# A change to a kernel

A Trainium2 kernel in raw Bass. Each change is traced through the code before it is run; then its result is given, and at the end why.

## The inputs

From the reference program:

~~~python
kernel_name = 'mk_vit_tower_postln_d2_tok_img768_r4_590d81'
~~~

The reference program's inputs, by name, type and shape:

~~~text
x: float32 [32, 96, 96, 3]
L0_tok_W_proj: float32 [768, 192]
L0_tok_b_proj: float32 [192]
L0_tok_cls_token: float32 [1, 1, 192]
L0_tok_pos_embedding: float32 [37, 192]
L0_attn_U_Q: float32 [96, 192]
L0_attn_V_Q: float32 [192, 96]
L0_attn_U_K: float32 [96, 192]
L0_attn_V_K: float32 [192, 96]
L0_attn_U_V: float32 [96, 192]
L0_attn_V_V: float32 [192, 96]
L0_attn_bias_q: float32 [192]
L0_attn_bias_k: float32 [192]
L0_attn_bias_v: float32 [192]
L0_attn_M_U: float32 [16, 64]
L0_attn_M_V: float32 [64, 16]
L0_ffn_slots: float32 [64, 192]
L0_ffn_scale: float32 [64]
L0_ffn_fc1_weight: float32 [64, 192, 768]
L0_ffn_fc1_bias: float32 [64, 768]
L0_ffn_fc2_weight: float32 [64, 768, 192]
L0_ffn_fc2_bias: float32 [64, 192]
L0_ffn_norm_weight: float32 [192]
L1_attn_Wq: float32 [192, 384]
L1_attn_Wk: float32 [192, 384]
L1_attn_Wv: float32 [192, 192]
L1_attn_lambda_p: float32 [12, 1, 1]
L1_attn_Wo: float32 [192, 192]
L1_attn_bo: float32 [192]
L1_ffn_P: float32 [8, 192, 16]
L1_ffn_C: float32 [8, 64, 16]
L1_ffn_W1: float32 [8, 64, 16, 32]
L1_ffn_b1: float32 [8, 64, 32]
L1_ffn_W2: float32 [8, 64, 32, 16]
L1_ffn_b2: float32 [8, 64, 16]
L1_ffn_G1: float32 [128, 64]
L1_ffn_g1b: float32 [64]
L1_ffn_G2: float32 [64, 192]
L1_ffn_g2b: float32 [192]
~~~

## The kernel

This version passes the check below. Parts that the changes do not touch are left out, as marked.

~~~python
from contextlib import ExitStack
import concourse.bass as bass
from concourse import mybir
B, T, D = 32, 37, 192
NPATCH = T - 1
PD = 768
PC = PD // 128
NH, HD = 12, 16
HH = NH // 2
FH = D // 2
R0 = 96
RM = 64
SLOTS = 64
# ... lines 14 to 16 left out
QP = 4
QB = 2 * QP
QUADS = PAIRS // QP
QT = QB * T
ROWS = 64 + T
GS = 4
GROUPS = SLOTS // GS
TOK = B * T
SEG, SR, SM, SH, SK, SG = 8, 16, 64, 32, 4, 64
CH = SM * SH // 128
TC = 396
TP = 3 * TC
TT = 10
TZ = TT * 128
PARTS = 3
# ... lines 32 to 35 left out
WORK = 12400
def tower(nc, io):
# ... lines 38 to 42 left out
    ds = bass.ds
    def spread(ap, axis, n):
        ap = ap.unsqueeze(axis)
        shape = list(ap.shape)
        shape[axis] = n
        return ap.to_broadcast(shape)
    def nth(step, per, n):
        return step * per + n
    def settle(eng, s, value):
        eng.wait_ge(s, value)
        eng.sem_inc(s_settled, 1)
    with ExitStack() as ctx:
# ... lines 55 to 60 left out
        TALL, SHORT = GS * HID, GS * HID // 2
        FC2 = HC * GS * D
        KH, ZW = 2 * QB * HH * T, SEG * TP // 2
        W1_WORDS = SEG * SM * SH // 2
        W1_AT = PARTS * 4 * TZ // 2 + ZW + 2 * 128 + 2 * SG + D
        early = sb("early", [128, PC * QB * T + PC * D + KH + 2 * SLOTS * B])
        stream = sb("stream", [128, W1_AT + W1_WORDS])
        def tenant(home, rows, at, shape, dt=f32):
            n = 1
            for x in shape:
                n *= x
            words = n // (2 if dt == bf16 else 1)
            ap = home[0:rows, at:at + words]
            if dt != f32:
                ap = ap.bitcast(dt)
            names = "abcde"[:len(shape)]
            kw = {c: x for c, x in zip(names, shape)}
            return ap.rearrange(f"p ({' '.join(names)}) -> p {' '.join(names)}", **kw)
        class Tenants:
            def __init__(self, home, at=0):
                self.home, self.at = home, at
            def __call__(self, shape, dt=f32):
                ap = tenant(self.home, shape[0], self.at, shape[1:], dt)
# ... lines 84 to 86 left out
                self.at += n // (2 if dt == bf16 else 1)
                assert self.at <= self.home.shape[1], (self.at, self.home.shape)
                return ap
        patches = tenant(early, 128, 0, [PC, QB, T])
# ... lines 91 to 97 stand in the diff
        fc2 = tenant(stream, 128, 2 * (TALL + SHORT), [2, HC, GS, D])
        fc1_b = tenant(stream, GS, 2 * (TALL + SHORT + FC2), [2, HID])
        k_heads1 = tenant(stream, FH, 12 * D, [2, 2, QB, HH, T])
        w1s = tenant(stream, ZR, W1_AT, [SEG, SM * SH], bf16)
# ... lines 102 to 106 left out
        gate_parts = tenant(stream, 128, 0, [PARTS, 4, TZ], bf16)
        zs = tenant(stream, ZR, PARTS * 4 * TZ // 2, [SEG, TP], bf16)
        ws = tenant(early, PARTS * 32, 0, [2 * SEG, TP], bf16)
# ... lines 110 to 117 left out
        prep = Tenants(early, PC * QB * T + PC * D + KH)
# ... lines 119 to 143 left out
        slots_t = sb("slots_t", [FH, 2, SLOTS])
        slot_sel = sb("slot_sel", [GS, 128])
# ... lines 146 to 149 left out
        work = sb("work", [128, WORK])
        w = Tenants(work)
        v_blk = w([128, QB, HH, 2 * (HD + 1)])
# ... lines 153 to 166 left out
        shared = w.at
        H_STRIDE = 64
        h_t = w([FH, 2, QB, H_STRIDE])
        q_t = w([FH, 2, 2, QB * T])
        sq = attn2
        shifted = w([128, 2, NH, T])
        probs_t = w([128, 2, HH, ROWS])
        tok_t = w([FH, QP, 2, ROWS])
# ... lines 175 to 181 stand in the diff
        dw2 = r([128, QP, T])
        disp = r([128, QP, SLOTS])
        ce = r([128, QP, SLOTS])
        de = r([128, QP, T])
        cw = sb("cw", [128, QP, 2 * SLOTS])
        w = Tenants(work, shared)
        tall_ring = w([128, 2, GS * B])
        short_ring = w([128, 2, GS * B])
# ... lines 190 to 192 left out
        moe_end = w.at
        w = Tenants(work)
        w2 = w([128, CH, SEG, 32])
        unit_at = w.at
        act_out = w([128, 4, 416])
        gated = w([128, 8, 416])
        unit_end = w.at
        z = w([128, TZ])
        mlp_out = w([128, 2, 416])
        left_a = w([128, SEG * SM])
        gate_t = w([128, SEG * SM])
# ... lines 204 to 207 left out
        w = Tenants(work, unit_at)
        z_parts = w([128, PARTS, TP], bf16)
        z_left = tenant(work, 128, unit_end + TZ, [TP])
        scored_b = w([128, 2, SEG, SM + SK])
        gate_e_b = w([128, SEG * SM])
        gate_b = w([128, SEG * SM])
        left_b = w([128, SEG * SM])
# ... lines 215 to 217 left out
        gate_sum_b = w([128, 2, SEG])
        assert w.at <= unit_end
        w = Tenants(early)
        scored_c = w([128, 2, SEG, SM + SK])
        gate_e_c = w([128, SEG * SM])
        gate_c = w([128, SEG * SM])
        left_c = w([128, SEG * SM])
        top8_c = w([128, SEG, 8])
        top4_c = w([128, SEG, 8])
        top_e_c = w([128, SEG, SK])
        gate_sum_c = w([128, 2, SEG])
        scored = [tenant(rowc[:, :, :].rearrange("p a d -> p (a d)"), 128, 0, [2, SEG, SM + SK]), scored_b, scored_c]
        gate_e = [tenant(cw[:, :, :].rearrange("p j s -> p (j s)"), 128, 0, [SEG * SM]), gate_e_b, gate_e_c]
        gate = [tenant(early, 128, SEG * TP + SEG * SM, [SEG * SM]), gate_b, gate_c]
        gate_left = [left_a, left_b, left_c]
        top8, top4 = [top8_a, top8_b, top8_c], [top4_a, top4_b, top4_c]
        top_e, gate_sum = [top_e_a, top_e_b, top_e_c], [gate_sum_a, gate_sum_b, gate_sum_c]
        w = Tenants(early)
        y2 = w([128, PAIRS, D])
        x3_t = w([FH, 2, B, T])
        comb_r = w([128, QP, ROWS])
        P = ctx.enter_context(nc.psum_tensor("P", [128, 8, 512], f32))
# ... lines 240 to 251 left out
        s_consts = sem("s_consts_set")
# ... lines 253 to 265 left out
        s_xp = sem("s_xn_pairs")
# ... lines 267 to 286 left out
        def pe_turn(pe, L, it, src, ready, per, past=0):
            for j in range(QP):
                pe.wait_ge(ready, nth(it, per, past * per + j + 1))
                for kc in range(2):
                    at = ((j % 2) * 2 + kc) * 128
# ... lines 292 to 295 left out
        def take_turned(eng, copy, L, it, g, dst):
            eng.wait_ge(L["h_turned"], nth(it, 2, g + 1))
            src = P[0:FH, 4 + g, :].rearrange("p (j k e r) -> p j k e r", j=2, k=2, e=2)
            for j in range(2):
                copy(dst[:, :, 4 * g + 2 * j:4 * g + 2 * j + 2, 0:T], src[:, j, :, :, 0:T]).then_inc(L["h_t"], 1)
        def pe_qk(pe, L, it, which, w_q, w_k):
            pe.wait_ge(L["h_t"], nth(it, QP, QP))
            for m in which:
                for w, at, made in ((w_q, 4 * m, "q_made"), (w_k, 4 * m + 2, "k_made")):
                    for mc in range(2):
# ... lines 306 to 308 left out
                        mm.then_inc(L[made], 1)
# ... lines 310 to 366 left out
        def pe_attention(pe, L, it, maps, k_heads, after_first=None, before_turn=None, beside_mix=None):
# ... lines 368 to 403 left out
        def dve_v(dve, L, it, maps, bias):
            for half in range(2):
                dve.wait_ge(L["v_made"], nth(it, 2, half + 1))
                for e in range(2):
                    rows = slice(64 * e, 64 * e + T)
                    src = P[rows, v_bank(maps) + half, 0:4 * FH].rearrange("p (b h d) -> p b h d", b=4, d=HD)
                    dst = v_blk[rows, 4 * half:4 * half + 4, :, e * (HD + 1):e * (HD + 1) + HD]
# ... lines 411 to 416 left out
        def dve_softmax(dve, L, it, maps, u):
# ... lines 418 to 423 left out
            dve.tensor_tensor(shifted[0:ROWS, u % 2, :, :], src, spread(row_max[0:ROWS, u % 2, :], 2, T),
                              ALU.subtract).then_inc(L["shifted"], 1)
# ... lines 426 to 435 left out
        def act_attention(act, L, it, maps, after_first=None):
# ... lines 437 to 444 left out
        def dve_norm(dve, L, it, maps, u):
# ... lines 446 to 461 left out
            dve.tensor_tensor(out, o[:, :, 0:HD], spread(by, 2, HD), ALU.mult).then_inc(L["normed"], 1)
            if m:
                dve.wait_ge(L["normed"], nth(it, U, u + 1))
                dve.tensor_tensor(attn[0:ROWS, j, :], attn[0:ROWS, j, :], attn2[0:ROWS, j % 2, :],
                                  ALU.subtract).then_inc(L["mapped"], 1)
        def dve_attention(dve, L, it, maps, between=None):
# ... lines 468 to 475 left out
        def pe_turn_rows(pe, it, src, ready, turned, bank):
            for j in range(QP):
                pe.wait_ge(ready, nth(it, QP, j + 1))
                for kc in range(2):
                    at = ((j % 2) * 2 + kc) * ROWS
# ... lines 481 to 499 left out
        def ln_scale(dve, L, it, src, dst):
            dve.wait_ge(L["rstd"], nth(it, 1, 1))
            for j in range(QP):
                dve.tensor_scalar(dst[0:ROWS, j, :], src[0:ROWS, j, :], mv[0:ROWS, j, 0:1], rstd[0:ROWS, j:j + 1],
                                  ALU.subtract, ALU.mult).then_inc(L["h_out"], 1)
# ... lines 505 to 558 left out
        s_zc = sem("s_z_taken")
        s_zp = sem("s_z_split_steps")
# ... lines 561 to 576 left out
        s_g0 = sem("s_gate_first_part")
        s_g1 = sem("s_gate_second_part")
        s_g2 = sem("s_gate_third_part")
        s_gl = sem("s_gate_rest")
        s_ws = sem("s_gate_parts_stacked")
# ... lines 582 to 604 left out
        def moe_sync(sp):
# ... lines 606 to 609 left out
            def gather(groups, at, to):
                for u in range(2):
                    sp.wait_ge(s_yd[u], 16 + 16 * (groups // 2))
                for e in range(2):
                    sp.dma_start(y2[64 * e + at:64 * e + to, :, :],
                                 y_dram.rearrange("s (p e) d -> e s p d", e=2)[e, at:to]).then_inc(s_y2, 16)
# ... lines 616 to 624 left out
            for dst, name in ((w_q1, "w_q1"), (w_k1, "w_k1"), (w_v1, "w_v1"), (w_o1, "w_o1")):
                sp.dma_start(dst, io[name]).then_inc(s_late, 16)
# ... lines 627 to 630 left out
            for dst, name in ((z_proj, "z_proj"), (out1_w, "out1_w"), (out2_w, "out2_w"),
                              (score_w, "score_w")):
                sp.dma_start(dst, io[name]).then_inc(s_late2, 16)
            sp.wait_ge(s_split_out, 16 * 5)
            w1v = w1_dram.rearrange("n (s r) c -> n r s c", r=SR)
            for k, part in enumerate((0, 0, 0, 1, 1, 2)):
                sp.dma_start(w1s[SR * k:SR * (k + 1), :, :], w1v[part]).then_inc(s_w1s, 16)
            b1v = b1_dram.rearrange("n (o s a) c -> n o s (a c)", o=1, s=SEG)
            for part in range(PARTS):
                sp.dma_start(w1s[6 * SR + part:6 * SR + part + 1, :, :], b1v[part]).then_inc(s_w1s, 16)
        def moe_pe(pe):
            def first(it, u):
# ... lines 643 to 654 left out
                for n in range(2):
                    for j in range(GS):
                        mm = pe.matmul(P[32 * j:32 * j + B, 2 * u + n, 0:HID // 2], short_ring[:, u, B * j:B * (j + 1)],
                                       fc1_short[:, u, j % 2, n * (HID // 2):(n + 1) * (HID // 2)],
                                       start=False, stop=True, skip_group_check=True)
                mm.then_inc(s_hid, 1)
            def second(it, u):
# ... lines 662 to 667 left out
                pe.matmul(P[:, 6 + u, 0:D], slot_sel[:, :], fc2_b[:, u, :],
                          start=True, stop=False, skip_group_check=True)
                pe.wait_ge(s_ht, nth(it, 2, u + 1))
                for c in range(HC):
                    for j in range(GS):
                        mm = pe.matmul(P[32 * j:32 * j + B, 6 + u, 0:D], hidden_t[:, u, c, B * j:B * (j + 1)],
                                       fc2[:, u, c, j, :], start=False, stop=(c == HC - 1), skip_group_check=True)
# ... lines 675 to 684 left out
        def moe_act(act):
            act.wait_ge(s_yt, 2 + 2 * QUADS)
            def stage(it, u):
                act.copy(tall_ring[:, u, :],
# ... lines 689 to 695 stand in the diff
                act.activation(hidden[:, u, :, :], P[:, 2 * u:2 * u + 2, 0:HID // 2], ACT.Gelu).then_inc(s_act, 1)
            stage(0, 0)
            stage(0, 1)
# ... lines 699 to 713 left out
        def split_pool(pool):
            def parts(rows, cols, out, base):
                src, left = split_in[0:rows, 0:cols], split_left[0:rows, 0:cols]
                pool.tensor_copy(out[:, 0, :], src).then_inc(s_split, 1)
                pool.wait_ge(s_split, base + 1)
                pool.tensor_tensor(left, src, out[:, 0, :], ALU.subtract).then_inc(s_split, 1)
# ... lines 720 to 722 left out
                pool.tensor_tensor(out[:, 2, :], left, out[:, 1, :], ALU.subtract).then_inc(s_split, 1)
# ... lines 724 to 740 left out
            for n in range(2):
                pool.dma_start(split_in[0:PARTS * 32, :], io["gate_sel"][:, n]).then_inc(s_split_in, 16)
                pool.wait_ge(s_split_in, 16 * (7 + n))
                pool.tensor_copy(gate_sel[:, 4 * n:4 * n + 4, :].rearrange("p c m -> p (c m)"),
                                 split_in[0:PARTS * 32, :]).then_inc(s_split, 1)
# ... lines 746 to 752 left out
        def l1_pe(pe):
            def combine(quad, j):
                pe.wait_ge(s_cr, nth(quad, 1, 1))
                pe.matmul(P[0:ROWS, 2 + j % 2, MIX:MIX + D], comb_r[:, j, :],
                          y2[:, ds(quad * QP + j, 1), :].rearrange("p a d -> p (a d)"),
                          start=True, stop=True, skip_group_check=True).then_inc(s_mix, 1)
            def turn_x3(quad):
                for j in range(QP):
                    pe.wait_ge(LO["h_out"], nth(quad, QP, j + 1))
                    for kc in range(2):
                        at = ((j % 2) * 2 + kc) * 128
# ... lines 764 to 798 left out
        def l1_dve(dve):
            def combined(quad, j):
                dve.wait_ge(s_mix, nth(quad, QP, j + 1))
                dve.tensor_tensor(xn[0:ROWS, j:j + 1, :], P[0:ROWS, 2 + j % 2, MIX:MIX + D].unsqueeze(1),
                                  h1_all[0:ROWS, ds(quad * QP + j, 1), :], ALU.add).then_inc(L0["resid"], 1)
# ... lines 804 to 843 left out
        def take_x3(eng, copy, quad, g):
            eng.wait_ge(LO["h_turned"], nth(quad, 2, g + 1))
            src = P[0:FH, 4 + g, :].rearrange("p (j k e r) -> p j k e r", j=2, k=2, e=2)
            for j in range(2):
                copy(x3_t[:, :, ds(quad * QB + (4 * g + 2 * j), 2), :], src[:, j, :, :, 0:T]).then_inc(LO["h_t"], 1)
# ... lines 849 to 862 left out
        def l1_pool(pool):
            def stage(quad):
                pool.tensor_copy(comb_r[:, :, :], combine_all[:, ds(quad * QP, QP), :]).then_inc(s_cr, 1)
            def step(it, first, last):
# ... lines 867 to 872 left out
                pool.tensor_tensor(h3_all[0:ROWS, ds(it * QP, QP), :], h_out[0:ROWS, :, :],
                                   spread(rowc[0:ROWS, 5, :], 1, QP), ALU.add).then_inc(s_h3, 1)
# ... lines 875 to 882 left out
        def prep_pe(pe):
# ... lines 884 to 899 left out
            for kc in range(2):
                pe.transpose(P[0:FH, 5, kc * SLOTS:(kc + 1) * SLOTS], slot_dir[:, kc * FH:(kc + 1) * FH],
                             ident[0:SLOTS, 0:SLOTS])
# ... lines 903 to 905 left out
        def prep_dve(dve):
            dve.memset(P[:, :, :], 0.0).then_inc(s_psum0, 1)
            dve.memset(negh[:, :], -0.5).then_inc(s_consts, 1)
# ... lines 909 to 915 stand in the diff
            dve.wait_ge(s_small, SMALL)
            dve.tensor_reduce(pair_rows[:, :], ident[:, :].rearrange("p (q a) -> p a q", a=2), AX,
                              ALU.add).then_inc(s_prep_misc, 1)
            dve.tensor_tensor(embed_add[:, :], rowc[:, 0, :], rowc[:, 1, :], ALU.add).then_inc(s_prep_misc, 1)
            dve.tensor_tensor(bias_km[:, :, :], spread(bias_qk[:, 1, :], 2, HH), spread(hmask[:, :], 1, 2),
# ... lines 921 to 937 left out
            dve.tensor_copy(embed_add_t[:, :, :], P[0:FH, 5, 128:128 + 2 * T].rearrange("p (k t) -> p k t", k=2)).then_inc(s_prep_misc, 1)
            dve.memset(h_t[:, :, :, :], 0.0).then_inc(s_prep_misc, 1)
            dve.tensor_copy(slots_t[:, :, :], P[0:FH, 5, 0:2 * SLOTS].rearrange("p (k s) -> p k s", k=2)).then_inc(s_prep_misc, 1)
# ... lines 941 to 947 stand in the diff
        def embed(pe, q):
            pe.wait_ge(s_patches, 16 * (q + 1))
            for mc in range(2):
                embed_half(pe, q, mc)
        def embed_half(pe, q, mc):
            for c in range(PC):
                mm = pe.matmul(P[0:FH, embed_bank(q, mc), 0:QT], w_patch[:, c, mc * FH:(mc + 1) * FH],
                               patches[:, c, :, :], start=(c == 0), stop=(c == PC - 1))
            mm.then_inc(s_emb, 1)
        def embed_bank(q, mc):
# ... lines 958 to 964 stand in the diff
                    pe.wait_ge(L0["normed"], QP * q)
                pe_qk(pe, L0, q, (0,), w_q0, w_k0)
                if q >= 1:
# ... lines 968 to 978 left out
            def tok_rows(q):
                for j in range(QP):
                    pe.wait_ge(s_tok, QP * q + j + 1)
                    for kc in range(2):
                        at = ((j % 2) * 2 + kc) * ROWS
                        mm = pe.transpose(P[0:FH, 3 + 3 * (j // 2), at:at + ROWS], tok[0:ROWS, j, kc * FH:(kc + 1) * FH],
# ... lines 985 to 987 left out
            def logits(q):
                for j in range(QP):
                    pe.wait_ge(s_tokt, 2 * q + j // 2 + 1)
                    for kc in range(2):
# ... lines 992 to 1003 stand in the diff
                for j in range(QP):
                    for e in range(2):
                        r = slice(64 * e, 64 * e + SLOTS)
                        mm = pe.matmul(P[64 * e:64 * e + T, 3, j * SLOTS:(j + 1) * SLOTS], dw[r, j, :], ident[r, r],
                                       start=True, stop=True, skip_group_check=True)
# ... lines 1009 to 1012 left out
            def slot_inputs(q):
                pe.wait_ge(s_dt, q + 1)
                pe.wait_ge(s_xp, q + 1)
# ... lines 1016 to 1018 left out
                for e in range(2):
                    rows = slice(64 * e, 64 * e + T)
                    for j in range(QP):
# ... lines 1022 to 1032 stand in the diff
                    pe.wait_ge(s_patches, 16 * (q + 1))
                    pe.wait_ge(L0["v_ready"], 4 * q)
                    if q >= 2:
                        pe.wait_ge(s_tokt, 2 * (q - 1))
# ... lines 1037 to 1078 left out
        def crossed(row):
            return row.rearrange("t (r k) -> t k r", k=2)
        def by_half(row):
            return row.rearrange("t (k r) -> t k r", k=2)
# ... lines 1083 to 1089 stand in the diff
        def h_first(q):
            return h1_all[:, q * QP:(q + 1) * QP, :]
        def l0_dve(dve):
            dve.wait_ge(s_prep_misc, PREP_MISC)
            def embedded(q, mc):
# ... lines 1095 to 1098 left out
                dve.tensor_tensor(h_t[:, mc, :, 0:T], P[0:FH, embed_bank(q, mc), 0:QT].rearrange("p (b t) -> p b t", t=T),
                                  spread(embed_add_t[:, mc, :], 1, QB), ALU.add).then_inc(L0["h_t"], 2)
# ... lines 1101 to 1103 left out
            def shares(q):
                lg = P[0:ROWS, 7, 0:QP * SLOTS].rearrange("p (j s) -> p j s", j=QP)
                lt = P[:, 7, QP * SLOTS:QP * SLOTS + QP * T].rearrange("p (j t) -> p j t", j=QP)
                dve.wait_ge(s_lg, q + 1)
                dve.wait_ge(s_lt, q + 1)
                dve.tensor_reduce(rmx[0:ROWS, 0, :], lg, AX, ALU.max).then_inc(s_cd, 1)
                dve.tensor_reduce(rmx[:, 3, :], lt, AX, ALU.max).then_inc(s_cd, 1)
                dve.wait_ge(s_cd, 11 * q + 1)
                dve.tensor_tensor(cw2[0:ROWS, :, :], lg, spread(rmx[0:ROWS, 0, :], 2, SLOTS), ALU.subtract).then_inc(s_cd, 1)
                dve.wait_ge(s_cd, 11 * q + 2)
                dve.tensor_tensor(dw2[:, :, :], lt, spread(rmx[:, 3, :], 2, T), ALU.subtract).then_inc(s_cd, 1)
            def weights(q):
# ... lines 1116 to 1132 left out
                dve.tensor_tensor(dw[:, :, :], de[:, :, :], spread(rmx[:, 5, :], 2, T), ALU.mult).then_inc(s_cd, 1)
            def dispatch(q):
# ... lines 1135 to 1137 left out
                dve.tensor_copy(disp[0:ROWS, :, :], P[0:ROWS, 3, 0:QP * SLOTS].rearrange("p (j s) -> p j s", j=QP)).then_inc(s_dt, 1)
            def mixed(q, j):
# ... lines 1140 to 1152 left out
                dve.scalar_tensor_tensor(crossed(x[0:ROWS, j, :]), by_half(attn[0:ROWS, j, :]), mv[0:ROWS, j, 0:1],
                                         by_half(rowc[0:ROWS, 2, :]), ALU.subtract, ALU.mult).then_inc(s_xw, 1)
# ... lines 1155 to 1174 left out
            for q in range(QUADS):
# ... lines 1176 to 1179 left out
                if q:
                    shares(q - 1)
# ... lines 1182 to 1197 left out
            shares(QUADS - 1)
            weights(QUADS - 1)
            dispatch(QUADS - 1)
            dve.wait_ge(s_y, 2 * QUADS - 1)
# ... lines 1202 to 1208 stand in the diff
                    act.wait_ge(L0["h_turned"], 2 * q + g + 1)
                    act.copy(h_first(q)[0:ROWS, 2 * g:2 * g + 2, :].rearrange("p j d -> p (j d)"),
                             P[0:ROWS, 4 + g, 0:2 * D]).then_inc(s_hin, 1)
            def rows(q):
                for g in range(2):
                    act.wait_ge(s_tokp, 2 * q + g + 1)
                    act.copy(tok_t[:, 2 * g:2 * g + 2, :, :].rearrange("p j k t -> p (j k t)"),
# ... lines 1216 to 1221 left out
            def combine_rows(q):
                act.wait_ge(s_cp, q + 1)
                act.copy(combine_all[:, q * QP:(q + 1) * QP, :],
                         P[:, 7, 0:QP * ROWS].rearrange("p (j t) -> p j t", j=QP)).then_inc(s_ct, 1)
            def slot_rows(q):
                if q + 1 < QUADS:
                    act.wait_ge(s_y, 2 * q + 1)
                    take_y(act.copy, q, 0)
                act.wait_ge(s_y, 2 * q + 2)
                take_y(act.copy, q, 1)
            front(0)
            for q in range(QUADS):
                act_exp(act, L0, q, 1, 0)
                if q:
                    rows(q - 1)
# ... lines 1237 to 1250 left out
            rows(QUADS - 1)
# ... lines 1252 to 1254 left out
        def l0_pool(pool):
            for q in range(QUADS):
# ... lines 1257 to 1262 left out
                pool.tensor_tensor(norms[0:ROWS, 2:4, :], norms[0:ROWS, 0:2, :], spread(negh[0:ROWS, :], 1, 2),
# ... lines 1264 to 1273 left out
                for j in range(QP):
                    pool.tensor_scalar(h1_all[0:ROWS, q * QP + j, :], attn[0:ROWS, j, :], mv[0:ROWS, j, 0:1],
                                       norms[0:ROWS, 2, j:j + 1], ALU.subtract, ALU.mult).then_inc(L0["h_out"], 1)
# ... lines 1277 to 1284 stand in the diff
            sp.sem_inc(s_yt, 2)
            sp.sem_inc(LO["h_t"], QP)
            for u in range(2):
                sp.sem_inc(s_yd[u], 16)
            for dst, name in SMALL_LOADS:
                sp.dma_start(dst[:], io[name]).then_inc(s_small, 16)
            moe_sync_first(sp)
            for q in range(1, QUADS):
# ... lines 1293 to 1299 stand in the diff
        AHEAD = 2
        STACKED = 16 * 4 * PARTS
        FIRST = 3
        WIDE = [384, 384, 416]
        FROM = [0, 384, 768]
        def part_of(c):
            return slice(FROM[c], FROM[c] + WIDE[c])
        PRODUCTS = [(0, 0), (0, 1), (1, 0), (0, 2), (1, 1), (2, 0)]
        BEGINS = {3: 0, 4: 24, 5: 74, 6: 98, 7: NU + 18, 8: NU + 42, 9: NU + 74}
        def beside(n, at):
            for t, begin in BEGINS.items():
                if n == begin + at:
                    return t
        def kit(t):
            return t if t < FIRST else 0
        def score_bank(t):
            return 3 + t if t < FIRST else gate_bank(t)
        def gate_bank(t):
            return (6, 7, 3)[t] if t < FIRST else 7 if t in (3, 4, 7, 8) else 6
        def mlp_sync(sp):
# ... lines 1320 to 1322 left out
            sp.wait_ge(s_zp, SPLIT)
            sp.dma_start(z_dram.rearrange("n p t -> p n t"), z_parts[:, :, :]).then_inc(s_zd, 16)
            sp.wait_ge(s_zd, 16)
            zv = z_dram.rearrange("n (s r) t -> n r s t", r=SR)
            for k, part in enumerate((0, 1, 2, 0, 1, 0)):
                sp.dma_start(zs[SR * k:SR * (k + 1), :, :], zv[part]).then_inc(s_zs, 16)
            for n in range(3):
# ... lines 1330 to 1342 stand in the diff
            pe.wait_ge(LO["h_t"], QP + QP * QUADS)
            pe.wait_ge(s_late2, 16 * 4)
            for n, (at, cols) in enumerate(CHUNKS):
                for kc in range(2):
                    mm = pe.matmul(P[:, n, 0:cols], z_proj[:, kc, :],
                                   x3_t[:, kc, :, :].rearrange("p b t -> p (b t)")[:, at:at + cols],
                                   start=(kc == 0), stop=(kc == 1))
                mm.then_inc(s_z, 1)
            def scores(t):
                if t < FIRST:
                    pe.wait_ge(s_zc, min(3, -(-(t + 1) * 128 // TC)))
                elif t in (4, 6, 8):
                    pe.wait_ge(s_gq, t - FIRST)
# ... lines 1356 to 1369 left out
            def hidden_rows(n):
# ... lines 1371 to 1374 left out
                pe.matmul(P[:, n % 3, 0:WIDE[c]], w1s[:, seg, (hh * (CH // 2) + i) * 128:(hh * (CH // 2) + i + 1) * 128],
                          zs[:, seg, part_of(c)], start=True, stop=True).then_inc(s_u1, 1)
            def gate_rows(n):
                c, sq, hh, i, j = UNITS[n]
                if n % NU == 0:
                    pe.wait_ge(s_ws, (c + 1) * STACKED)
# ... lines 1381 to 1395 left out
            def expert_out(n):
# ... lines 1397 to 1399 left out
                pe.matmul(P[32 * j:32 * j + 32, 6 + sq, 0:WIDE[c]], w2[:, hh * (CH // 2) + i, seg, :], gated[:, n % 8, 0:WIDE[c]],
                          start=False, stop=(hh == 1 and i == CH // 2 - 1), skip_group_check=True).then_inc(s_u2, 1)
# ... lines 1402 to 1437 left out
        def mlp_act(act):
            act.wait_ge(LO["h_out"], QP * QUADS)
            for n, (at, cols) in enumerate(CHUNKS):
                act.wait_ge(s_z, n + 1)
                act.copy(z[:, at:at + cols], P[:, n, 0:cols]).then_inc(s_zc, 1)
            act.wait_ge(s_h3, QUADS)
            act.wait_ge(s_zb, 1)
            def take_scores(t):
                act.wait_ge(s_sc, t + 1)
                if t >= FIRST:
                    act.wait_ge(s_rp, t)
                    act.wait_ge(s_sh, t)
                act.copy(scored[kit(t)][:, 0, :, 0:SM],
                         P[:, score_bank(t), :].rearrange("p (s m) -> p s m", m=SM)).then_inc(s_sr, 1)
# ... lines 1452 to 1457 left out
            def first_part(t):
                act.wait_ge(s_gt, t + 1)
                act.copy(gate_parts[:, 0, :, columns(t)],
                         P[:, gate_bank(t), :].rearrange("p (s t) -> p s t", s=4)).then_inc(s_g0, 1)
            def second_part(t):
                act.wait_ge(s_gl, t + 1)
                act.copy(gate_parts[:, 1, :, columns(t)],
                         gate_left[kit(t)][:, :].rearrange("p (s t) -> p s t", s=4)).then_inc(s_g1, 1)
            def take_gates(t):
                act.wait_ge(s_gt, t + 1)
                act.wait_ge(s_g2, t)
                act.copy(gate_t[:, :], P[:, gate_bank(t), :]).then_inc(s_gq, 1)
            def take_sum(c, sq):
                act.wait_ge(s_u2, c * NU + (sq + 1) * (NU // 2))
                act.copy(mlp_out[:, sq, 0:WIDE[c]], P[:, 6 + sq, 0:WIDE[c]]).then_inc(s_ac, 1)
            def out_rows(c):
                act.wait_ge(s_o1, c + 1)
                act.activation(out_t[:, part_of(c)], P[0:SG, 7, 0:WIDE[c]], ACT.Gelu_apprx_tanh,
# ... lines 1476 to 1486 stand in the diff
                first_part(t)
                second_part(t)
            act.wait_ge(s_g2, FIRST)
            for n in range(3 * NU):
# ... lines 1491 to 1493 left out
                cols = WIDE[n // NU]
                act.activation(act_out[:, n % 4, 0:cols], P[:, n % 3, 0:cols], ACT.Gelu_apprx_tanh).then_inc(s_ua, 1)
# ... lines 1496 to 1512 left out
        def mlp_dve(dve):
            dve.wait_ge(LO["h_out"], QP * QUADS)
            dve.memset(z[:, TOK:TZ], 0.0).then_inc(s_zb, 1)
            dve.wait_ge(LO["h_t"], QP + QP * QUADS)
            dve.wait_ge(s_h3, QUADS)
            for u in range(FIRST):
                dve.memset(scored[u][:, 0, :, SM:SM + SK], LOW).then_inc(s_zb, 1)
# ... lines 1520 to 1531 left out
            def four(t):
# ... lines 1533 to 1535 left out
                dve.tensor_tensor(top_e[u][:, :, :], top8[u][:, :, 0:SK], top8[u][:, :, 0:1].to_broadcast([128, SEG, SK]),
                                  ALU.subtract).then_inc(s_t4, 1)
# ... lines 1538 to 1545 left out
            def shares(t):
                u = kit(t)
                dve.wait_ge(s_ge, 2 * t + 1)
                dve.tensor_reduce(gate_sum[u][:, 0, :], top_e[u][:, :, :], AX, ALU.add).then_inc(s_gs, 1)
                dve.wait_ge(s_gs, 2 * t + 1)
                dve.reciprocal(gate_sum[u][:, 1, :], gate_sum[u][:, 0, :]).then_inc(s_gs, 1)
            def select(t):
                u = kit(t)
                dve.wait_ge(s_gn, t + 1)
                dve.wait_ge(s_rp, t + 1)
                if t >= FIRST:
                    dve.wait_ge(s_gt, t)
                dve.scalar_tensor_tensor(gate[u][:, :].rearrange("p (s m) -> p s m", m=SM), scored[u][:, 1, :, 0:SM], LOW,
                                         gate_e[u][:, :].rearrange("p (s m) -> p s m", m=SM),
                                         ALU.is_equal, ALU.mult).then_inc(s_gate, 1)
            def rest(t):
                dve.wait_ge(s_g0, t + 1)
                dve.tensor_tensor(gate_left[kit(t)][:, :].rearrange("p (s t) -> p s t", s=4),
                                  P[:, gate_bank(t), :].rearrange("p (s t) -> p s t", s=4),
                                  gate_parts[:, 0, :, columns(t)], ALU.subtract).then_inc(s_gl, 1)
            def top(t):
# ... lines 1567 to 1582 stand in the diff
                dve.wait_ge(s_ua, n + 1)
                dve.wait_ge(s_bc, n + 1)
                if n >= 8:
                    dve.wait_ge(s_u2, n - 7)
                cols = WIDE[n // NU]
                dve.tensor_tensor(gated[:, n % 8, 0:cols], act_out[:, n % 4, 0:cols], P[:, 3 + n % 3, 0:cols],
# ... lines 1589 to 1601 left out
                if t:
                    shares(t)
                t = beside(n, 19)
                if t:
                    select(t)
        def mlp_pool(pool):
            def shifted_scores(t):
                u = kit(t)
                pool.wait_ge(s_mx, t + 1)
                if t >= FIRST:
                    pool.wait_ge(s_gate, t)
                pool.tensor_tensor(gate_e[u][:, :].rearrange("p (s m) -> p s m", m=SM), scored[u][:, 0, :, 0:SM],
                                   top8[u][:, :, 0:1].to_broadcast([128, SEG, SM]), ALU.subtract).then_inc(s_sh, 1)
            def scaled(t):
# ... lines 1616 to 1618 left out
                pool.tensor_tensor(gate_e[u][:, :].rearrange("p (s m) -> p s m", m=SM),
                                   gate_e[u][:, :].rearrange("p (s m) -> p s m", m=SM),
                                   spread(gate_sum[u][:, 1, :], 2, SM), ALU.mult).then_inc(s_gn, 1)
            def third_part(t):
                pool.wait_ge(s_g1, t + 1)
                if t >= FIRST:
                    pool.wait_ge(s_gl, t + 1)
                pool.tensor_tensor(gate_parts[:, 2, :, columns(t)], gate_left[kit(t)][:, :].rearrange("p (s t) -> p s t", s=4),
                                   gate_parts[:, 1, :, columns(t)], ALU.subtract).then_inc(s_g2, 1)
            def parts(t):
                g = gate_t[:, :].rearrange("p (s t) -> p s t", s=4)
                pool.wait_ge(s_gq, t + 1 - FIRST)
                pool.tensor_copy(gate_parts[:, 0, :, columns(t)], g).then_inc(s_g0, 1)
                pool.wait_ge(s_g0, t + 1)
                left = gate_left[kit(t)][:, :].rearrange("p (s t) -> p s t", s=4)
                pool.tensor_tensor(left, g, gate_parts[:, 0, :, columns(t)], ALU.subtract).then_inc(s_gl, 1)
                pool.wait_ge(s_gl, t + 1)
                pool.tensor_copy(gate_parts[:, 1, :, columns(t)], left).then_inc(s_g1, 1)
# ... lines 1637 to 1648 left out
        def last_pe(pe):
            for q in range(QUADS):
# ... lines 1651 to 1654 left out
                for j in range(QP):
                    for e in range(2):
                        b = q * QB + 2 * j + e
                        mm = pe.matmul(P[64 * e:64 * e + T, 2 + 2 * (q % 2) + j // 2, (j % 2) * D:(j % 2 + 1) * D],
                                       out_t[:, b * T:(b + 1) * T], out2_w[:, :], start=True, stop=True,
                                       skip_group_check=True)
# ... lines 1661 to 1824 left out
~~~

## The check

Each version is built for the chip and then run in the instruction-level simulator with its race detector on. The run must end, and the outputs must be finite and agree with the reference within bounds. A version can fail by a data race, a semaphore race, a deadlock, NaN or inf, wrong values, a read of memory that it has not written, or a refusal by the build. The simulator fills memory that was never written with NaN and refuses most reads of bytes that still belong to an earlier tile.

## Change 1, to the kernel above

~~~diff
--- before.py
+++ after.py
@@ -91,7 +91,7 @@
         w_patch = tenant(early, 128, PC * QB * T, [PC, D])
         k_heads0 = tenant(early, FH, PC * QB * T + PC * D, [1, 2, QB, HH, T])
         y_tall = tenant(early, 128, PC * QB * T + PC * D + KH, [SLOTS, B])
-        y_short = tenant(early, 128, PC * QB * T + PC * D + KH + SLOTS * B, [SLOTS // 2, B])
+        y_short = tenant(early, 128, PC * QB * T + PC * D + KH + SLOTS * B, [SLOTS, B])
         fc1_tall = tenant(stream, 128, 0, [2, GS, HID])
         fc1_short = tenant(stream, 128, 2 * TALL, [2, GS // 2, HID])
         pair_rows = sb("pair_rows", [128, 2])
@@ -175,7 +175,7 @@
         xn = w([128, QP, D])
         tok = h_out
         xn_q = [xn, h_in]
-        xn_pair = tenant(work, 128, shared + 2 * QB * H_STRIDE + 2 * QT, [QP, 130])
+        xn_pair = tenant(work, 128, shared + 2 * QB * H_STRIDE + 2 * QT, [QP, 128])
         r = Tenants(stream, 2 * (TALL + SHORT + FC2 + HID))
         cw2 = r([128, QP, SLOTS])
         dw = r([128, QP, T])
@@ -689,7 +689,7 @@
                          y_tall[:, ds(it * 2 * GS + u * GS, GS), :].rearrange("p s b -> p (s b)")).then_inc(s_yr, 1)
                 for a in range(2):
                     act.activation(short_ring[:, u, a * 2 * B:(a + 1) * 2 * B],
-                                   y_short[:, ds(it * GS + u * (GS // 2), GS // 2), :].rearrange("p s b -> p (s b)"),
+                                   y_short[:, ds(it * 2 * GS + u * GS + a * (GS // 2), GS // 2), :].rearrange("p s b -> p (s b)"),
                                    ACT.Copy, scale=pair_rows[:, a:a + 1]).then_inc(s_yr, 1)
             def active(it, u):
                 act.wait_ge(s_hid, nth(it, 2, u + 1))
@@ -909,7 +909,6 @@
             dve.memset(v_blk[:, :, :, :], 0.0).then_inc(s_vz, 1)
             dve.memset(cw[:, :, :], 0.0).then_inc(s_consts, 1)
             dve.memset(probs[:, :, :, :, :], 0.0).then_inc(s_consts, 1)
-            dve.memset(xn_pair[:, :, :], 0.0).then_inc(s_consts, 1)
             dve.wait_ge(s_vz, 1)
             dve.memset(v_blk[0:T, :, :, HD:HD + 1], 1.0).then_inc(s_consts, 1)
             dve.memset(v_blk[64:64 + T, :, :, 2 * HD + 1:2 * HD + 2], 1.0).then_inc(s_consts, 1)
@@ -941,7 +940,7 @@
         PREP_MISC = 10
         def prep_pool(pool):
             pool.wait_ge(s_slot, 1)
-            pool.wait_ge(s_consts, 6)
+            pool.wait_ge(s_consts, 5)
             pool.tensor_scalar(slot_n[:, 1:2], slot_n[:, 0:1], TINY, None, ALU.max).then_inc(s_prep_pool, 1)
             pool.wait_ge(s_prep_pool, 1)
             pool.tensor_tensor(slot_n[:, 2:3], slot_n[:, 1:2], negh[0:SLOTS, 0:1], ALU.pow).then_inc(s_prep_pool, 1)
@@ -958,7 +957,7 @@
             return 2 + mc if q == 0 else 6
         def l0_pe(pe):
             pe.wait_ge(s_prep_misc, PREP_MISC)
-            pe.wait_ge(s_consts, 6)
+            pe.wait_ge(s_consts, 5)
             def front(q):
                 if q >= 1:
                     pe.wait_ge(L0["shifted"], QP * q)
@@ -992,12 +991,11 @@
                         mm = pe.matmul(P[0:ROWS, 7, j * SLOTS:(j + 1) * SLOTS], tok_t[:, j, kc, :], slots_t[:, kc, :],
                                        start=(kc == 0), stop=(kc == 1), skip_group_check=True)
                 mm.then_inc(s_lg, 1)
-                for j in range(QP):
-                    for e in range(2):
-                        for kc in range(2):
-                            mm = pe.matmul(P[64 * e:64 * e + SLOTS, 7, QP * SLOTS + j * T:QP * SLOTS + (j + 1) * T], slots_t[:, kc, :],
-                                           tok_t[:, j, kc, 64 * e:64 * e + T],
-                                           start=(kc == 0), stop=(kc == 1), skip_group_check=True)
+                for e in range(2):
+                    for kc in range(2):
+                        mm = pe.matmul(P[64 * e:64 * e + SLOTS, 7, QP * SLOTS:QP * SLOTS + QP * T], slots_t[:, kc, :],
+                                       tok_t[:, :, kc, 64 * e:64 * e + T],
+                                       start=(kc == 0), stop=(kc == 1), skip_group_check=True)
                 mm.then_inc(s_lt, 1)
             def turn_weights(q):
                 pe.wait_ge(s_cd, 11 * q + 11)
@@ -1022,11 +1020,9 @@
                         pe.matmul(P[:, y_bank(e), j * SLOTS:(j + 1) * SLOTS], xn_q[q % 2][rows, j, 0:128],
                                   disp[rows, j, :], start=True, stop=True, skip_group_check=True)
                     for j in range(QP):
-                        at = QP * SLOTS + j * (SLOTS // 2)
-                        for a in range(2):
-                            mm = pe.matmul(P[:, y_bank(e), at:at + SLOTS // 2], xn_pair[rows, j, 1 - a:129 - a],
-                                           disp[rows, j, :].rearrange("t (g a s) -> t a g s", a=2, s=2)[:, a],
-                                           start=(a == 0), stop=(a == 1), skip_group_check=True)
+                        at = (QP + j) * SLOTS
+                        mm = pe.matmul(P[:, y_bank(e), at:at + SLOTS], xn_pair[rows, j, :], disp[rows, j, :],
+                                       start=True, stop=True, skip_group_check=True)
                     mm.then_inc(s_y, 1)
             def next_half(q, mc):
                 if mc == 0:
@@ -1083,7 +1079,7 @@
         def y_bank(e):
             return 7 - e
         def take_y(copy, q, e):
-            for y, at, n in ((y_tall, 0, SLOTS), (y_short, QP * SLOTS, SLOTS // 2)):
+            for y, at, n in ((y_tall, 0, SLOTS), (y_short, QP * SLOTS, SLOTS)):
                 dst = y[:, :, q * QB:(q + 1) * QB].rearrange("p s (j e) -> p e j s", e=2)[:, e]
                 ins = copy(dst, P[:, y_bank(e), at:at + QP * n].rearrange("p (j s) -> p j s", j=QP))
             ins.then_inc(s_yt, 1)
@@ -1202,7 +1198,7 @@
             take_y(dve.tensor_copy, QUADS - 1, 0)
         def l0_act(act):
             act.wait_ge(s_prep_misc, PREP_MISC)
-            act.wait_ge(s_consts, 6)
+            act.wait_ge(s_consts, 5)
             def front(q):
                 act_q(act, L0, q, 1, (0,), bias_qm, k_heads0)
                 for g in range(2):
@@ -1277,8 +1273,8 @@
                 settle(pool, s_xn, QP * q + QP)
                 if q:
                     settle(pool, s_y, 2 * q)
-                pool.tensor_copy(xn_pair[0:ROWS, :, 1:129].rearrange("p j (r a) -> p j r a", a=2)[:, :, :, 0],
-                                 xn_q[q % 2][0:ROWS, :, 128:D]).then_inc(s_xp, 1)
+                pool.tensor_copy(xn_pair[0:ROWS, :, :].rearrange("p j (r a) -> p j r a", a=2),
+                                 spread(xn_q[q % 2][0:ROWS, :, 128:D], 3, 2)).then_inc(s_xp, 1)
         def l0_sync(sp):
             sp.dma_start(w_patch[:, :, :], io["w_patch"]).then_inc(s_wpatch, 16)
             sp.dma_start(patches[:, :, :, :], io["patches"][0]).then_inc(s_patches, 16)
@@ -1293,7 +1289,7 @@
                 sp.wait_ge(s_emb, 2 * q)
                 sp.dma_start(patches[:, :, :, :], io["patches"][q]).then_inc(s_patches, 16)
         CHUNKS = [(n * TC, min(TC, TOK - n * TC)) for n in range(3)]
-        SPLIT = 4
+        SPLIT = 12
         UNITS = [(c, sq, hh, i, j) for c in range(3) for sq in range(2) for hh in range(2) for i in range(CH // 2)
                  for j in range(4)]
         NU = len(UNITS) // 3
@@ -1330,13 +1326,14 @@
                 if n:
                     sp.wait_ge(s_ws, n * STACKED)
                 tiles = -(-(FROM[n] + WIDE[n]) // 128)
-                sp.wait_ge(s_g1, tiles)
-                sp.wait_ge(s_g2, tiles)
-                for part in range(PARTS):
-                    for q in range(4):
-                        dst = ws[32 * part:32 * (part + 1), :, part_of(n)]
-                        sp.dma_start(dst.rearrange("p (s q) t -> p q s t", q=4)[:, q],
-                                     gate_parts[32 * q:32 * (q + 1), part, :, part_of(n)]).then_inc(s_ws, 16)
+                for part, made in enumerate((s_g0, s_g1, s_g2)):
+                    sp.wait_ge(made, tiles)
+                    stage_gates(sp, n, part)
+        def stage_gates(eng, n, part):
+            for q in range(4):
+                dst = ws[32 * part:32 * (part + 1), :, part_of(n)]
+                eng.dma_start(dst.rearrange("p (s q) t -> p q s t", q=4)[:, q],
+                              gate_parts[32 * q:32 * (q + 1), part, :, part_of(n)]).then_inc(s_ws, 16)
         def columns(t):
             return slice(t * 128, (t + 1) * 128)
         def mlp_pe(pe):
@@ -1476,11 +1473,7 @@
                                bias=out1_b[:, 0:1]).then_inc(s_ot, 1)
             for t in range(FIRST):
                 take_scores(t)
-            act.wait_ge(s_zc, 3)
-            act.copy(z_parts[:, 0, :], z[:, 0:TP]).then_inc(s_zp, 1)
             exps(0)
-            act.wait_ge(s_zp, 2)
-            act.copy(z_parts[:, 1, :], z_left[:, :]).then_inc(s_zp, 1)
             exps(1)
             exps(2)
             for t in range(FIRST):
@@ -1567,16 +1560,28 @@
                 largest(t, 0, SEG)
                 four(t)
                 mark(t, 0, SEG)
+            def split_z(n):
+                at, cols = CHUNKS[n]
+                here = slice(at, at + cols)
+                dve.wait_ge(s_zc, n + 1)
+                dve.tensor_copy(z_parts[:, 0, here], z[:, here]).then_inc(s_zp, 1)
+                dve.wait_ge(s_zp, 4 * n + 1)
+                dve.tensor_tensor(z_left[:, here], z[:, here], z_parts[:, 0, here], ALU.subtract).then_inc(s_zp, 1)
+                dve.wait_ge(s_zp, 4 * n + 2)
+                dve.tensor_copy(z_parts[:, 1, here], z_left[:, here]).then_inc(s_zp, 1)
+                dve.wait_ge(s_zp, 4 * n + 3)
+                dve.tensor_tensor(z_parts[:, 2, here], z_left[:, here], z_parts[:, 1, here], ALU.subtract).then_inc(s_zp, 1)
+            for n in range(3):
+                split_z(n)
             top(0)
-            dve.wait_ge(s_zp, 1)
-            dve.tensor_tensor(z_left[:, :], z[:, 0:TP], z_parts[:, 0, :], ALU.subtract).then_inc(s_zp, 1)
             top(1)
+            shares(0)
             top(2)
-            dve.wait_ge(s_zp, 3)
-            dve.tensor_tensor(z_parts[:, 2, :], z_left[:, :], z_parts[:, 1, :], ALU.subtract).then_inc(s_zp, 1)
-            for t in range(FIRST):
-                shares(t)
-                select(t)
+            shares(1)
+            select(0)
+            shares(2)
+            select(1)
+            select(2)
             for t in range(FIRST):
                 rest(t)
             for n in range(3 * NU):
~~~

### Trace

1. The hunks in order:
   - `y_short` grows to `[SLOTS, B]` in `early`, and `xn_pair` shrinks to `[QP, 128]` in `work`.
   - The MoE `stage` takes a new `y_short` index.
   - The `xn_pair` memset goes, and three `s_consts` waits fall from 6 to 5.
   - In `logits`, the transposed product in bank 7 becomes one matmul pair per `e`.
   - In `slot_inputs`, the short product takes 64 columns per `j` in banks 7 and 6. `take_y` follows.
   - The Pool copy into `xn_pair` duplicates each value.
   - `SPLIT` goes from 4 to 12. The z split moves from ACT and DVE to DVE alone, chunk by chunk.
   - In `mlp_sync`, `stage_gates` is issued after a separate wait on `s_g0`, `s_g1` or `s_g2` per part.
   - `shares(0)` moves ahead of `top(2)`, and after it the other `shares` and the `select` of the first tiles are interleaved.

2. `y_short` space. `early` ends with `2 * SLOTS * B` words after the `KH` part. `y_tall` takes 64*32 = 2048 and `y_short` now takes 2048, so the total is exactly 4096. It fits.

3. Short layout. `xn_pair[p, j, 2r+a]` is column 128+r of `xn_q` for both values of a, so output partition 2r+a holds that column for every slot. `stage` reads slots `it*8 + u*4 + a*2` and the next one, scaled by `pair_rows[:, a]`, which is 1 where p%2 == a. For it=0, u=1, a=1 these are slots 6 and 7, and `short_ring` columns 2B:4B are j=2,3. `first` reads `fc1_short[:, u, j % 2]` for j=2,3, whose odd partitions belong to a=1. For the last trip (it=7, u=1, a=1) the slots are 62 and 63, inside 64. The values match the old scheme.

4. Does anything still need the `xn_pair` zeros? The new copy writes all 128 columns of rows 0:101, and the matmul reads rows 0:37 and 64:101. The input is `[101,4,64]` spread to `[101,4,64,2]`, a legal zero-step read from SBUF on Pool. The rewrite at q waits `settle(pool, s_y, 2 * q)`, which covers the last reads. Visible increments of `s_consts` after the removal are `negh`, `cw`, `probs` and two `v_blk` memsets, which makes 5.

5. Bank 7 and bank 6 columns. The short product spans (4+j)*64, so 256 to 512, exactly the end of the bank. Each matmul has `start=True, stop=True`, so nothing depends on an older written-bit. `take_y` reads 256:512. This closes.

6. Transposed logits. The output is 4*37 = 148 columns, 256:404. The moving operand is `[96, 4, 37]`, in order (j, t). The embed product likewise pairs a flat output with a `[QB, T]` operand. For each `e` the kc=0 matmul starts and kc=1 adds, with nothing between them. The quadrants of e=0 and e=1 are disjoint. All four j of `tok_t` are waited for earlier, in the first loop. This closes.

7. z split counts. Each `split_z(n)` adds 4 to `s_zp`, so three trips give 12 = `SPLIT`. The waits are 1,2,3, then 5,6,7, then 9,10,11, all met by DVE's own preceding increments. No deadlock, and ACT no longer increments `s_zp`.

8. z split columns. `CHUNKS` is (0,396), (396,396), (792,392), as TOK = 1184. The old code wrote 0:TP = 0:1188. Columns 1184:1188 of all three parts now get no write, yet `sp.dma_start(z_dram..., z_parts[:, :, :])` reads them. The later consumer `zs[:, seg, part_of(c)]` ends at 768+416 = 1184, so no product uses them. The bytes lie in `work` at words 4096+592, +1186 and +1780. Whether earlier tenants wrote them on all 128 partitions depends on lines 153 to 166, which are left out. This stays a possible fault.

9. `shares`/`select` order. `shares(0)` needs `s_ge` 1 from `exps(0)`, which needs `top(0)`. `shares(1)` needs `s_ge` 3, and `shares(2)` needs 5, after `top(2)`. `select(0)` needs `s_gn` 1, which follows `shares(0)`. The printed waits form no cycle, and each kit has its own buffers.

10. Gate staging, n=0. `tiles` = 384/128 = 3. The old code waited `s_g1 >= 3` and `s_g2 >= 3` before any DMA into `ws`. The new code waits `s_g0 >= 3` and at once issues the four part-0 DMAs. The source `gate_parts[:, 0]`, columns 0:384, is complete then. The count is 12 DMAs of 16 = 192 = `STACKED`.

11. Is the destination free at that moment? `ws = tenant(early, PARTS * 32, 0, [2 * SEG, TP], bf16)` starts at word 0 of `early`, with rows of 1188/2 = 594 words. The third kit also starts at word 0 of `early`:
   - `scored_c`: 2*8*68 = 1088 words, 0:1088
   - `gate_e_c`: 1088:1600
   - `gate_c`: 1600:2112
   - `left_c`: 2112:2624

   For part 0, q=0 the DMA writes rows 0, 4, 8, 12. Row 4 with columns 0:384 is words 2376:2568 on partitions 0:32, inside `left_c`.

12. Who uses `left_c` after `s_g0` reaches 3? `kit(2)` is 2 and `gate_left[2]` is `left_c`. `rest(2)` does `dve.wait_ge(s_g0, t + 1)`, so it waits for 3, and then writes all of `left_c`. The DMA and `rest(2)` are released by the same third increment, from ACT's `first_part(2)`. SP does not wait on `s_gl`, and DVE does not wait on `s_ws` there. Nothing orders the two writes.

13. Could an earlier SP wait cover it? Before the loop stand the `s_zp` and `s_zd` waits and the zs DMAs. For n=0 the `if n:` wait is skipped. The z split finishes on DVE before `top(0)`, so `s_zp >= 12` says nothing about `rest(2)`. The DMA writes go through ports of their own, and the Trainium skill's DMA page gives the completion semaphore as the ordering an author has. The overlap is not closed.

14. The readers are exposed too. ACT's `second_part(2)` reads `left_c` on partitions 0:32 after `s_gl` 3, while part 0 may land on it. Part 1, released by `s_g1 >= 3`, writes partitions 32:64 while Pool's `third_part(2)`, released by that same `s_g1` count, reads `left_c`. Only the old wait on `s_g2 >= 3` stood after all of these.

15. Weighing. The layout, PSUM and count changes close. The unwritten z tail comes earlier in time but rests on left-out layout, and its values feed no product. The `ws` DMAs against `left_c` form an unordered write-write and write-read pair, with an overlap computed from printed sizes, on every run. The forecast is a race in SBUF between the part-0 gate DMA and `rest(2)` or its readers.

Verdict before the run: it fails with a data race (chance of passing: 4 in 100).

### Result

The version read memory that it had not written, or went out of bounds.

~~~text
RuntimeError: Attempt to read data for sbuf tensor work (id: 28) accessed memory that's partially uninitialized
~~~

## Trying a fix

Step 8 found this: the message's tensor `work` holds `z_parts`, whose columns 1184:1188 the final DMA to `z_dram` reads unwritten. Every split must reach `TP`, after the `z` memset. The unordered writes of steps 11 to 14 into `left_c` need mending too.

~~~diff
--- before.py
+++ after.py
@@ -1326,4 +1326,6 @@
                 if n:
                     sp.wait_ge(s_ws, n * STACKED)
+                else:
+                    sp.wait_ge(s_g2, FIRST)
                 tiles = -(-(FROM[n] + WIDE[n]) // 128)
                 for part, made in enumerate((s_g0, s_g1, s_g2)):
@@ -1562,6 +1564,5 @@
                 mark(t, 0, SEG)
             def split_z(n):
-                at, cols = CHUNKS[n]
-                here = slice(at, at + cols)
+                here = slice(n * TC, (n + 1) * TC)
                 dve.wait_ge(s_zc, n + 1)
                 dve.tensor_copy(z_parts[:, 0, here], z[:, here]).then_inc(s_zp, 1)
@@ -1572,4 +1573,5 @@
                 dve.wait_ge(s_zp, 4 * n + 3)
                 dve.tensor_tensor(z_parts[:, 2, here], z_left[:, here], z_parts[:, 1, here], ALU.subtract).then_inc(s_zp, 1)
+            dve.wait_ge(s_zb, 1)
             for n in range(3):
                 split_z(n)
~~~

Three slices of 396 columns fill 0:1188, and `s_zb` 1 orders the zeroed tail of `z` before its split. `SPLIT` stays 12. For n=0, `s_g2` at `FIRST` follows `rest(2)`, `second_part(2)` and `third_part(2)`, so `left_c` is free before `ws` is written. Later chunks keep their waits per part. The remaining risk lies in left-out lines: the order on Pool, or another semaphore count that the new DVE order disturbs. Chance of passing: 84 in 100.

The patched version passed the check.

The run confirms that the gap in `z_parts` is closed; the patched version was not run on a chip. The patch cures both faults found in the code, but the race over `left_c` was never reported, and no run tested the `s_g2` or `s_zb` wait alone. "Every split must reach `TP`" is false: only `split_z(2)` must. The first chunk gives up staging per part; moving `left_c` clear of the bytes of `ws`, if the left-out layout has room, would let the new wait go and keep it.

## Why change 1 failed

The stated check decides the case: memory that a DMA reads but that was never written fails, used or not. Before the change, the operations over `0:TP` wrote the tail from the zeros of `dve.memset(z[:, TOK:TZ], 0.0)`.

By the printed lines, this fault alone would not change a result on a chip: `zs[:, seg, part_of(c)]` stops at column 1184, so no printed product uses the stray values.

The trace in hindsight. Step 8 found the cause: "Columns 1184:1188 of all three parts now get no write". Step 15 then ranked it below the race, because the values feed no product, and so its forecast and the verdict named the wrong failure. The check does not ask whether a value is used; it refuses the read itself.

The DMA comes before all gate staging in `mlp_sync`, so this fault would be met first. Only an older write of those bytes on all 128 partitions could have hidden it, and the run shows that no such write covered them all.

The second fault, steps 11 to 14, recounts correctly: row 4 covers words 2376:2568 inside `left_c` at 2112:2624, and `s_g0` at 3 releases both the DMA and `rest(2)`. No run showed it, since the check stopped earlier. The patched version does not have it: for n=0, SP waits for `s_g2` at `FIRST`, and so for `third_part(2)`, before any DMA into `ws`.

To carry over. When a whole-width write is cut into chunks, compare the end of the last chunk with the full width that any later instruction or DMA reads. A padding tail that a DMA reads before anything has written its bytes fails a check for unwritten memory, even if no product uses it.
